# A change to a kernel

A Trainium2 kernel in raw Bass. Each change is traced through the code before it is run; then its result is given, and at the end why.

## The inputs

From the reference program:

~~~python
kernel_name = 'mk_sandwich_d1_jaxref_r8_5a1ea3'
~~~

The reference program's inputs, by name, type and shape:

~~~text
L0_attn_x: float32 [8, 512, 128]
L0_attn_ln_gamma: float32 [128]
L0_attn_ln_beta: float32 [128]
L0_attn_w_qkv: float32 [128, 3072]
L0_attn_w_out: float32 [1024, 128]
L0_ffn_centroids: float32 [8, 128]
L0_ffn_ln_g: float32 [8, 128]
L0_ffn_ln_b: float32 [8, 128]
L0_ffn_w1: float32 [8, 512, 128]
L0_ffn_b1: float32 [8, 512]
L0_ffn_w2: float32 [8, 128, 512]
L0_ffn_b2: float32 [8, 128]
~~~

## The kernel

This version passes the check below. Parts that the changes do not touch are left out, as marked.

~~~python
from contextlib import ExitStack
import numpy as np
import concourse.bass as bass
from concourse import mybir
F32 = mybir.dt.float32
F32R = mybir.dt.float32r
I32 = mybir.dt.int32
U32 = mybir.dt.uint32
ALU = mybir.AluOpType
ACT = mybir.ActivationFunctionType
AX = mybir.AxisListType
B, N, D = 8, 512, 128
H, DH = 16, 64
E, F = 8, 512
P = 128
EPS = 1e-5
SCALE = DH ** -0.5
NP = H // 2
PAIRS = B * NP
KT = N // P
TILES = B * KT
HALF = DH // 2
WC = 2 * P
FC = F // P
AHEAD = 5
BEHIND = 5
RING = 2 * KT
SLOTS = TILES + E - 1
CAP = B * N + P
ROWS = E * CAP + P
XH, XS, X1, ALPHA, REST, TOKEN, ROW = 0, D, 2 * D, 3 * D, 3 * D + 1, 3 * D + 2, 3 * D + 4
NO_TOKEN = 1 << 20
def sandwich_program(nc, x, wqk, wv, wo, rope, gb, cent_t, eg, eb, w1t, b1, w2t, b2, out):
    rows = nc.dram_tensor("rows", (ROWS, ROW), F32, kind="Internal").ap()
    den_row = nc.dram_tensor("den_row", (2, N), F32, kind="Internal").ap()
    rden_row = nc.dram_tensor("rden_row", (2, N), F32, kind="Internal").ap()
    ctx = ExitStack()
    with ctx:
        def sem(name):
            return ctx.enter_context(nc.semaphore(name))
        def keep(name, shape, dt=F32):
            return ctx.enter_context(nc.sbuf_tensor(name, shape, dt))
# ... lines 43 to 71 left out
        def at(name, shape, dt=F32):
            return attn.enter_context(nc.sbuf_tensor(name, shape, dt))
# ... lines 74 to 105 left out
        def ff(name, shape, dt=F32):
            return ffn.enter_context(nc.sbuf_tensor(name, shape, dt))
# ... lines 108 to 117 left out
        NB = 4
# ... lines 119 to 129 left out
        bank = [ctx.enter_context(nc.psum_tensor(f"bank{i}", [P, 512], F32)) for i in range(4)]
        st_ps = ctx.enter_context(nc.psum_tensor("st_ps", [P, 2, N], F32))
        mx_ps = ctx.enter_context(nc.psum_tensor("mx_ps", [P, 2, N], F32))
# ... lines 133 to 153 left out
        xt_in = sem("xt_in")
        wo_in = [sem("wo_in0"), sem("wo_in1")]
        qk_proj = sem("qk_proj")
# ... lines 157 to 195 left out
        q_route = sem("q_route")
        q_scat = sem("q_scat")
# ... lines 198 to 222 left out
        Q_STEPS = 15
        F_STEPS = 3
        def ge(eng, s, v):
            if isinstance(v, int) and v <= 0:
                return
            eng.wait_ge(s, v)
        def pairs(eng, body):
            body(0, True, False)
            body(1, True, False)
            with eng.Fori(2, BEHIND) as m:
                body(m, True, False)
            body(BEHIND, True, True)
            with eng.Fori(BEHIND + 1, TILES - AHEAD) as m:
                body(m, True, True)
            with eng.Fori(TILES - AHEAD, TILES - 2) as m:
                body(m, False, True)
            body(TILES - 2, False, True)
            body(TILES - 1, False, True)
        def m_is(m, value):
            return isinstance(m, int) and m == value
        def batch(m):
            return m // KT
        def slots(eng, step):
            def one(t, u):
                step(t, u % NB, lambda d: not isinstance(t, int) or 0 <= t + d < SLOTS)
# ... lines 248 to 255 left out
        def turn(t, u):
            return t // NB if isinstance(t, int) else (t - u) // NB
# ... lines 258 to 261 left out
        def _(sp):
            def load_x(T):
                ge(sp, p_v, 4 * T - 2)
                src = x_t[T] if isinstance(T, int) else x_t[bass.ds(T, 1)].rearrange("o p d -> p (o d)")
                sp.dma_start(xraw[:, :], src).then_inc(x_in, 16)
# ... lines 267 to 271 left out
            for T in range(1, AHEAD):
                load_x(T)
            def stage_qk(j, r, p):
                ge(sp, qk_proj, 2 * j - 2)
                sp.dma_start(wqk_st[:, r, :].bitcast(F32), wqk_all[:, p, :].bitcast(F32)).then_inc(qk_in[r], 16)
            def stage_v(j, r, p):
                ge(sp, v_proj, j - 1)
                sp.dma_start(wv_st[:, r, :], wv[p]).then_inc(wv_in[r], 16)
            def stage_out(j, r, p):
                ge(sp, out_mm, j - 1)
                sp.dma_start(wo_st[:, r, :], wo[p]).then_inc(wo_in[r], 16)
            def stage_x(m):
                ge(sp, v_proj, 2 * m)
                sp.wait_ge(p_xt, KT * batch(m) + KT)
                sp.dma_start(xt_st[:, :], xt[:, bass.ds(batch(m) % 2 * N, N)]).then_inc(xt_in, 16)
            def swap(j):
                sp.wait_ge(rope_read, 4 * j + 4)
                for q in range(4):
                    to, fr = q * HALF, (q ^ 1) * HALF
                    sp.dma_start(rope_w[to:to + HALF, :, :], rope_s[fr:fr + HALF, :, :]).then_inc(swap_in, 16)
            def den_spread(n):
                sp.wait_ge(den_copied, n + 1)
                for h in range(2):
                    sp.dma_start(den_row[h:h + 1, :], den_sb[h * DH:h * DH + 1, :]).then_inc(den_out, 16)
                sp.wait_ge(den_out, 32 * (n + 1))
                sp.dma_start(den8[:, :], den_row.rearrange("h (p c) -> (h p) c", c=8)).then_inc(den8_in, 16)
            def rden_spread(n):
                ge(sp, o_norm, n)
                sp.wait_ge(den_recip, n + 1)
                sp.dma_start(rden_row.rearrange("h (p c) -> (h p) c", c=8), rden8[:, :]).then_inc(rden_out, 16)
                sp.wait_ge(rden_out, 16 * (n + 1))
                for h in range(2):
                    sp.dma_start(rden[h * DH:(h + 1) * DH, :], rden_row[h:h + 1, :].to_broadcast([DH, N])).then_inc(rden_in, 16)
            def load_q(Q):
                ge(sp, q_scat, 16 * Q)
                sp.dma_start(pay[:, 0, X1:X1 + D], x_t[bass.ds(Q, 1)].rearrange("o p d -> p (o d)")).then_inc(q_in, 16)
            def body(m, prep, post):
                first = isinstance(m, int) and m == 0
                last = isinstance(m, int) and m == TILES - 1
                half = NP // 2
                for r in range(2):
                    n = 2 * m + r
                    if not r and prep:
                        load_x(m + AHEAD)
                    if not r and post:
                        load_q(m - BEHIND)
                    if not last:
                        swap(n + 2)
                    if not (first and not r):
                        den_spread(n - 1)
                    if r and not last:
                        stage_x(m + 1)
                    if not (isinstance(m, int) and m >= TILES - 2):
                        stage_qk(n + 4, r, (m + 2) % half * 2 + r)
                    if not first:
                        stage_out(n - 1, 1 - r, (m + r - 1) % half * 2 + 1 - r)
                    if not (last or m_is(m, TILES - 2) and r):
                        stage_v(n + 3, 1 - r, (m + 1 + r) % half * 2 + 1 - r)
                    if not (first and not r):
                        rden_spread(n - 1)
            for n in (0, 1):
                sp.wait_ge(s_whi, n + 1)
                sp.wait_ge(s_wlo, n + 1)
                stage_qk(n, n, n)
            stage_x(0)
            for n in (0, 1):
                stage_v(n, n, n)
                stage_out(n, n, n)
            swap(0)
            for n in (2, 3):
                sp.wait_ge(s_whi, NP)
                sp.wait_ge(s_wlo, NP)
                stage_qk(n, n - 2, n)
                if n == 2:
                    swap(1)
                    stage_v(2, 0, 2)
            sp.dma_start(w1s[:, :, :], w1t.rearrange("e d f -> d e f")).then_inc(s_ew, 16)
            sp.dma_start(w2s[:, :, :, :], w2t.rearrange("e (c p) d -> p e c d", p=P)).then_inc(s_ew, 16)
            sp.dma_start(egb[:, 0, :], eg).then_inc(s_ew, 16)
            sp.dma_start(egb[:, 1, :], eb).then_inc(s_ew, 16)
            sp.dma_start(cts[:, :], cent_t).then_inc(s_ew, 16)
            pairs(sp, body)
            den_spread(PAIRS - 1)
            stage_out(PAIRS - 1, 1, NP - 1)
            sp.wait_ge(q_scat, 16 * (TILES - BEHIND))
            for k in range(BEHIND):
                sp.dma_start(pay[:, k, X1:X1 + D], x_t[TILES - BEHIND + k]).then_inc(q_in, 16)
            rden_spread(PAIRS - 1)
            sp.wait_ge(out_read, PAIRS)
            sp.dma_start(b1s[:, :, :], b1.rearrange("(o e) f -> o e f", o=1).to_broadcast([P, E, F])).then_inc(s_eb, 16)
            sp.dma_start(b2s[:, :, :], b2.rearrange("(o e) f -> o e f", o=1).to_broadcast([P, E, D])).then_inc(s_eb, 16)
            sp.wait_ge(r_p, 2)
            sp.dma_start(rows[E * CAP:ROWS, :], fill[:, :]).then_inc(s_dummy, 16)
            sp.wait_ge(s_route, 1)
            sp.wait_ge(q_scat, 16 * TILES)
            sp.wait_ge(s_dummy, 16)
            sp.wait_ge(s_fill, 16 * E)
# ... lines 369 to 383 left out
        def _(pool):
            g = nc.gpsimd
            order = [0]
            def link(ins):
                order[0] += 1
                ins.then_inc(s_gc, 1)
                pool.wait_ge(s_gc, order[0])
            g.memset(ident[:, :], 0.0)
            g.memset(upper[:, :], 1.0)
# ... lines 393 to 411 left out
            def rstd(src, dst, stat, own, done, i):
                pool.wait_ge(stat, i + 1)
                g.tensor_tensor(dst, src, eps[:, :], ALU.add).then_inc(own, 1)
                pool.wait_ge(own, i + 1)
                g.tensor_tensor(dst, dst, minus_half[:, :], ALU.pow).then_inc(done, 1)
            def p_rs(T, i):
                rstd(pst[:, 7:8], prs[:, i:i + 1], p_stat, p_g, p_rstd, 2 * T + i)
            def q_rs(Q, i, k=0):
                rstd(stats[:, k, 7:8], rstd_q[:, k, 0:1], q_stat, q_g, q_rstd, Q * 3 + i)
            def low_x(T):
                pool.wait_ge(p_hi, T + 1)
                at_ = bass.ds(T % RING * P, P)
                g.tensor_tensor(xt_lo[:, at_], xt[:, at_], xt_hi[:, at_].bitcast(F32), ALU.subtract).then_inc(p_lo, 1)
            def low_weights(p):
                pool.wait_ge(s_whi, p + 1)
                g.tensor_tensor(wqk_all[:, p, WC:2 * WC], w_land[:, p, :], wqk_all[:, p, 0:WC].bitcast(F32),
                                ALU.subtract).then_inc(s_wlo, 1)
            for T in range(AHEAD):
                p_rs(T, 0)
                p_rs(T, 1)
                low_x(T)
                if T < 2:
                    low_weights(T)
            for p in range(2, NP):
                low_weights(p)
            def add_rope(j):
                pool.wait_ge(swap_in, 64 * (j + 1))
                ge(pool, hi_done, 6 * j)
                ge(pool, lo_done, 4 * j)
                g.tensor_tensor(roped[:, :, :], rope_c[:, :, :], rope_w[:, :, :], ALU.add).then_inc(rope_added, 1)
            def add_probs(n, r, kt, routed=None):
                if kt == 1:
                    ge(pool, den_mm, n - 1)
                else:
                    pool.wait_ge(pool_sum, 3 * n + kt - 1)
                if routed is not None:
                    pool.wait_ge(q_route, routed)
                pool.wait_ge(exp_done, 8 * n + 2 * kt + 2)
                first = probs[:, r, :, 0, :] if kt == 1 else psums[:, r, :, :]
                g.tensor_tensor(psums[:, r, :, :], first, probs[:, r, :, kt, :], ALU.add).then_inc(pool_sum, 1)
            def normalise(n, r):
                pool.wait_ge(rden_in, 32 * (n + 1))
                pool.wait_ge(o_copied, n + 1)
                ge(pool, out_mm, n)
                g.tensor_tensor(onorm[:, :], osb[:, r, :], rden[:, :], ALU.mult).then_inc(o_norm, 1)
            def scatter(k=0):
                g.indirect_dma_start(out=rows, out_offset=bass.IndirectOffsetOnAxis(ap=pos[:, k:k + 1], axis=0),
                                     in_=pay[:, k, :], in_offset=None).then_inc(q_scat, 16)
            def body(m, prep, post):
                first = isinstance(m, int) and m == 0
                last = isinstance(m, int) and m == TILES - 1
                T, Q = m + AHEAD, m - BEHIND
                for r in range(2):
                    n = 2 * m + r
                    if not r and prep:
                        p_rs(T, 0)
                    if not r and post:
                        q_rs(Q, 0)
                    if not first:
                        normalise(n - 2, r)
                    add_probs(n, r, 1)
                    if not r and post:
                        q_rs(Q, 1)
                    if not r and prep:
                        p_rs(T, 1)
                    if not last:
                        add_rope(n + 2)
                    add_probs(n, r, 2)
                    if r and prep:
                        low_x(T)
                    if not r and post:
                        q_rs(Q, 2)
                    add_probs(n, r, 3, Q + 1 if r and post else None)
                    if r and post:
                        scatter()
            add_rope(0)
            add_rope(1)
            pairs(pool, body)
            normalise(PAIRS - 2, 0)
            normalise(PAIRS - 1, 1)
            for i in range(3):
                for k in range(BEHIND):
                    pool.wait_ge(q_stat, 3 * (TILES - BEHIND) + i * BEHIND + k + 1)
                    g.tensor_tensor(rstd_q[:, k, 0:1], stats[:, k, 7:8], eps[:, :], ALU.add).then_inc(q_g, 1)
                    pool.wait_ge(q_g, 3 * (TILES - BEHIND) + i * BEHIND + k + 1)
                    g.tensor_tensor(rstd_q[:, k, 0:1], rstd_q[:, k, 0:1], minus_half[:, :], ALU.pow).then_inc(q_rstd, 1)
            for k in range(BEHIND):
                pool.wait_ge(q_route, TILES - BEHIND + k + 1)
                scatter(k)
            pool.wait_ge(out_read, PAIRS)
            g.memset(fill[:, :], 0.0).then_inc(r_p, 1)
            pool.wait_ge(r_p, 1)
            g.memset(fill[:, TOKEN:TOKEN + 1], float(NO_TOKEN)).then_inc(r_p, 1)
            pool.wait_ge(r_p, 2)
            pool.wait_ge(s_route, 1)
            for e in range(E):
                g.indirect_dma_start(out=rows, out_offset=bass.IndirectOffsetOnAxis(ap=fpos[:, e:e + 1], axis=0),
                                     in_=fill[:, :], in_offset=None).then_inc(s_fill, 16)
            def step(t, u, on):
                if on(-3):
                    pool.wait_ge(f_res, t - 2)
                    pool.wait_ge(f_tok, t - 2)
                if on(-1):
                    w = (u - 1) % NB
                    pool.wait_ge(f_stat, t)
                    g.tensor_tensor(frs[:, w, 0:1], fst[:, w, 7:8], eps[:, :], ALU.add).then_inc(f_g, 1)
                    pool.wait_ge(f_g, t)
                    g.tensor_tensor(frs[:, w, 0:1], frs[:, w, 0:1], minus_half[:, :], ALU.pow).then_inc(f_rstd, 1)
                if on(-3):
# ... lines 521 to 524 left out
                if on(-2):
                    w = (u - 2) % NB
                    pool.wait_ge(f_norm, t - 1)
                    g.tensor_tensor(ores[:, w, :], yrow[:, w, :], rest_in[:, w, X1 - XS:X1 - XS + D], ALU.add)\
                     .then_inc(f_res, 1)
            slots(pool, step)
        @block.scalar
        def _(act):
# ... lines 533 to 536 left out
            def high_x(T):
                act.wait_ge(p_xt, T + 1)
                at_ = bass.ds(T % RING * P, P)
                a.activation(xt_hi[:, at_], xt[:, at_], ACT.Copy).then_inc(p_hi, 1)
# ... lines 541 to 546 left out
            def copy_v(j, r):
                act.wait_ge(v_proj, j + 1)
                ge(act, av_done, j - 1)
                a.activation(vals[:, r].rearrange("p k d -> p (k d)"), scr0[:, :], ACT.Copy).then_inc(v_read, 1)
# ... lines 551 to 554 left out
            def copy_den(n):
                act.wait_ge(den_mm, n + 1)
                ge(act, den_out, 32 * n)
                a.activation(den_sb[:, :], aux_ps[:, :], ACT.Copy).then_inc(den_copied, 1)
            def split_q(j, r):
                act.wait_ge(rope_added, j + 1)
                ge(act, st_mm, 8 * (j - 1))
                for h in range(2):
                    src = roped[h * DH:(h + 1) * DH, 0, :]
                    a.activation(qq[0:DH, r, 0, h, :], src, ACT.Copy).then_inc(hi_done, 1)
                    a.activation(qq[DH:P, r, 0, h, :], src, ACT.Copy).then_inc(hi_done, 1)
            def split_k(j, r):
                for h in range(2):
                    half = slice(h * DH, (h + 1) * DH)
                    for c in range(2):
                        ins = a.activation(kk[half, r, c, h, :], roped[half, 1, :], ACT.Copy)
                    ins.then_inc(hi_done, 1)
            def exps(n, r, kt):
                for h in range(2):
                    act.wait_ge(st_mm, 8 * n + 2 * kt + h + 1)
                    if kt == 0 and h == 0:
                        ge(act, av_done, n - 1)
                        ge(act, pool_sum, 3 * (n - 1))
                    a.activation(probs[:, r, h, kt, :], st_ps[:, h, :], ACT.Exp, scale=SCALE).then_inc(exp_done, 1)
            def exp_alpha(Q, k=0):
                act.wait_ge(q_mx, Q + 1)
                a.activation(rt[:, k, 1:2], rt[:, k, 0:1], ACT.Exp, scale=-1.0).then_inc(q_ea, 1)
            def body(m, prep, post):
                first = isinstance(m, int) and m == 0
                last = isinstance(m, int) and m == TILES - 1
                for r in range(2):
                    n = 2 * m + r
                    more = not (last and r)
                    if not (first and not r):
                        copy_o(n - 1, 1 - r)
                    exps(n, r, 0)
                    if not (first and not r):
                        copy_den(n - 1)
                    exps(n, r, 1)
                    if more:
                        copy_v(n + 1, 1 - r)
                    if r and prep:
                        high_x(m + AHEAD)
                    exps(n, r, 2)
                    exps(n, r, 3)
                    if not last:
                        split_q(n + 2, r)
                        split_k(n + 2, r)
                    if r and post:
                        exp_alpha(m - BEHIND)
            split_q(0, 0)
            split_k(0, 0)
            copy_v(0, 0)
            split_q(1, 1)
            split_k(1, 1)
            pairs(act, body)
            copy_o(PAIRS - 1, 1)
            copy_den(PAIRS - 1)
            for k in range(BEHIND):
                exp_alpha(TILES - BEHIND + k, k)
            def step(t, u, on):
                if on(0):
# ... lines 617 to 621 left out
        def _(dve):
            v = nc.vector
            def stat(src, st, own):
                v.bn_stats(st[:, 0:6], src).then_inc(own, 1)
            def aggregate(st, done):
                v.bn_aggr(st[:, 6:8], st[:, 0:6]).then_inc(done, 1)
            def p_first(T):
                dve.wait_ge(x_in, 16 * (T + 1))
                ge(dve, p_rstd, 2 * T)
                stat(xraw[:, :], pst, p_v)
            def p_second(T):
                dve.wait_ge(p_rstd, 2 * T + 1)
                v.tensor_scalar(xn[:, 0, :], xraw[:, :], pst[:, 6:7], prs[:, 0:1], ALU.subtract, ALU.mult).then_inc(p_v, 1)
                dve.wait_ge(p_v, 4 * T + 2)
                stat(xn[:, 0, :], pst, p_v)
            def p_stats(T, i):
                dve.wait_ge(p_v, 4 * T + 1 + 2 * i)
            def p_mean():
                aggregate(pst, p_stat)
            def p_third(T):
                dve.wait_ge(p_rstd, 2 * T + 2)
                ge(dve, p_tr, T)
                v.tensor_scalar(xn[:, 1, :], xn[:, 0, :], pst[:, 6:7], prs[:, 1:2], ALU.subtract, ALU.mult).then_inc(p_v, 1)
            def p_fourth(T, m):
                dve.wait_ge(p_tr, T + 1)
                if m is not None:
                    dve.wait_ge(qk_proj, 4 * m + 4)
                    dve.wait_ge(xt_in, 16 * (m + 1))
                v.tensor_scalar(xt[:, bass.ds(T % RING * P, P)], aux_ps[:, 0:P], gbs[:, 0:1], gbs[:, 1:2],
                                ALU.mult, ALU.add).then_inc(p_xt, 1)
            for r in range(2):
                v.memset(kk[DH:P, r, 1, 0, :].bitcast(F32), 0.0)
                v.memset(kk[0:DH, r, 1, 1, :].bitcast(F32), 0.0).then_inc(s_clear, 1)
            v.memset(acc[:, :, :], 0.0).then_inc(s_clear, 1)
            dve.wait_ge(s_clear, 3)
            for r in range(2):
                v.memset(kk[DH:DH + KT, r, 1, 0, :].bitcast(F32), 1.0)
                v.memset(kk[0:KT, r, 1, 1, :].bitcast(F32), 1.0).then_inc(s_clear, 1)
            dve.wait_ge(s_const, 32)
            dve.wait_ge(s_gconst, 1)
            for T in range(AHEAD):
                p_first(T)
                p_stats(T, 0)
# ... lines 665 to 668 left out
                p_third(T)
                p_fourth(T, None)
            def rope_products(j, t):
                dve.wait_ge(qk_proj, 2 * j + t + 1)
                ge(dve, rope_added, j)
                ge(dve, swap_in, 64 * j)
                ps = (scr0, scr1)[t]
                v.tensor_tensor(rope_s[:, t, :], ps[:, :], cs[:, 1, :], ALU.mult).then_inc(rope_read, 1)
                v.tensor_tensor(rope_c[:, t, :], ps[:, :], cs[:, 0, :], ALU.mult).then_inc(rope_read, 1)
            def lay_max(j, r):
                dve.wait_ge(t_done, j + 1)
                ge(dve, st_mm, 8 * (j - 1))
                for h, half in ((0, slice(DH, P)), (1, slice(0, DH))):
                    v.tensor_tensor(qq[half, r, 1, h, :].rearrange("p (k n) -> p k n", k=KT),
                                    aux_ps[half, 0:P].rearrange("p (o n) -> p o n", o=1).to_broadcast([DH, KT, P]),
                                    cs[half, 2, :].rearrange("p (k n) -> p k n", k=KT), ALU.mult)\
                     .then_inc(mask_done, 1)
            def low_parts(j, r):
                dve.wait_ge(hi_done, 6 * j + 4)
                ge(dve, st_mm, 8 * (j - 1))
                for h in range(2):
                    half = slice(h * DH, (h + 1) * DH)
                    v.tensor_tensor(qq[half, r, 1, h, :], roped[half, 0, :], qq[half, r, 0, h, :].bitcast(F32),
                                    ALU.subtract).then_inc(lo_done, 1)
                dve.wait_ge(hi_done, 6 * j + 6)
                for h in range(2):
                    half = slice(h * DH, (h + 1) * DH)
                    under = slice((1 - h) * DH, (2 - h) * DH)
                    v.tensor_tensor(kk[under, r, 0, h, :], roped[half, 1, :], kk[half, r, 0, h, :].bitcast(F32),
                                    ALU.subtract).then_inc(lo_done, 1)
            def maxima(j, i):
                if i == 0:
                    ge(dve, t_done, j)
                dve.wait_ge(max_mm, 8 * j + i + 1)
                column = i % 2 * DH + i // 2
                v.tensor_reduce(mxp[:, column:column + 1], mx_ps[:, i % 2, :], AX.X, ALU.max).then_inc(max_read, 1)
            def recip(n):
                dve.wait_ge(den8_in, 16 * (n + 1))
                ge(dve, rden_out, 16 * n)
                v.reciprocal(rden8[:, :], den8[:, :]).then_inc(den_recip, 1)
            def add_out(n, b):
                dve.wait_ge(out_mm, n + 1)
                ge(dve, out_read, n)
                here = acc[:, :, :].rearrange("p t d -> p (t d)")[:, bass.ds(b % 2 * N, N)]
                v.tensor_tensor(here, here, scr1[:, :], ALU.add).then_inc(out_read, 1)
            def q_tile(Q, k, at_, num):
# ... lines 715 to 718 left out
                def mine(i, ins):
                    ins.then_inc(q_v, 1)
                    dve.wait_ge(q_v, at_(i))
                def stats_of(i):
                    dve.wait_ge(q_v, at_((1, 5, 6)[i]))
                def mean():
                    aggregate(st, q_stat)
                def a0(added):
                    dve.wait_ge(out_read, added)
                    ge(dve, q_scat, 16 * Q if k == 0 else 16 * (TILES - BEHIND))
                    stat(here, st, q_v)
                def a1():
                    dve.wait_ge(q_rstd, num(0) + 1)
                    mine(2, v.tensor_scalar(tm, here, st[:, 6:7], rs, ALU.subtract, ALU.mult))
                    dve.wait_ge(q_in, 16 * (Q + 1) if k == 0 and not isinstance(Q, int) or k == 0 and Q < TILES - BEHIND else 16 * TILES)
                    v.tensor_tensor(xa, xa, tm, ALU.add).then_inc(q_v, 1)
                    v.tensor_copy(here, nothing[:, :]).then_inc(q_v, 1)
                    dve.wait_ge(q_v, at_(4))
                    stat(xa, st, q_v)
                def a2():
                    dve.wait_ge(q_rstd, num(1) + 1)
                    ge(dve, q_xst, Q if k == 0 else 0)
                    v.tensor_scalar(xb, xa, st[:, 6:7], rs, ALU.subtract, ALU.mult).then_inc(q_xs, 1)
                    dve.wait_ge(q_xs, Q + 1)
                    stat(xb, st, q_v)
# ... lines 744 to 746 left out
                def copy_xs(transposed):
                    dve.wait_ge(q_xst, transposed)
                    v.tensor_copy(xst[:, k, :], aux_ps[:, 0:P]).then_inc(q_xsc, 1)
                def expert(c, ready):
                    dve.wait_ge(q_aff, ready)
                    af = aux_ps[:, c:c + E]
                    v.tensor_reduce(rt[:, k, 0:1], af, AX.X, ALU.max).then_inc(q_mx, 1)
                    dve.wait_ge(q_mx, Q + 1)
                    mine(8, v.tensor_scalar(ra[:, k, 0, :], af, rt[:, k, 0:1], float(2 * E), ALU.is_lt, ALU.mult))
                    mine(9, v.tensor_tensor(ra[:, k, 0, :], ra[:, k, 0, :], iota8[:, :], ALU.add))
                    mine(10, v.tensor_reduce(rt[:, k, 2:3], ra[:, k, 0, :], AX.X, ALU.min))
                    v.tensor_scalar(oh[:, k, :], iota8[:, :], rt[:, k, 2:3], None, ALU.is_equal).then_inc(q_oh, 1)
                def place(c, ready):
                    dve.wait_ge(q_ea, Q + 1)
                    mine(11, v.tensor_scalar(rt[:, k, 3:4], rt[:, k, 1:2], 1.0, None, ALU.add))
                    mine(12, v.reciprocal(pay[:, k, ALPHA:ALPHA + 1], rt[:, k, 3:4]))
                    v.tensor_scalar(pay[:, k, REST:REST + 1], pay[:, k, ALPHA:ALPHA + 1], -1.0, 1.0, ALU.mult, ALU.add)
                    v.tensor_copy(pay[:, k, TOKEN:TOKEN + 2], token[:, 0:1].to_broadcast([P, 2]))
                    dve.wait_ge(q_rank, ready)
                    mine(13, v.tensor_tensor(ra[:, k, 0, :], base[:, :], aux_ps[:, c:c + E], ALU.add))
                    v.tensor_tensor(base[:, :], base[:, :], aux_ps[:, c + E:c + 2 * E], ALU.add)
                    v.tensor_scalar(token[:, :], token[:, :], float(P), None, ALU.add)
                    mine(14, v.tensor_tensor(ra[:, k, 1, :], ra[:, k, 0, :], oh[:, k, :], ALU.mult))
                    mine(15, v.tensor_reduce(rt[:, k, 4:5], ra[:, k, 1, :], AX.X, ALU.add))
                    v.tensor_copy(pos[:, k:k + 1], rt[:, k, 4:5]).then_inc(q_route, 1)
                return a0, a1, a2, a3, copy_xs, expert, place, stats_of, mean
            def body(m, prep, post):
                first = isinstance(m, int) and m == 0
                last = isinstance(m, int) and m == TILES - 1
                T, Q = m + AHEAD, m - BEHIND
                if post:
                    a0, a1, a2, a3, copy_xs, expert, place, stats_of, mean = q_tile(
                        Q, 0, lambda i: Q * Q_STEPS + i, lambda i: Q * 3 + i)
                n, r = 2 * m, 0
                def both(i, between):
                    if prep and i < 2:
                        p_stats(T, i)
                    if post:
                        stats_of(i)
                    between()
                    if prep and i < 2:
                        p_mean()
                    if post:
                        mean()
                lay_max(n, r)
                if not last:
                    rope_products(n + 2, 0)
                    rope_products(n + 2, 1)
                maxima(n + 1, 0)
                maxima(n + 1, 1)
                if not first:
                    recip(n - 1)
                if prep:
                    p_first(T)
                if post:
                    a0(2 * m - 2)
                both(0, lambda: maxima(n + 1, 2))
                maxima(n + 1, 3)
                if post:
                    a1()
                if prep:
                    p_second(T)
                both(1, lambda: maxima(n + 1, 4))
                maxima(n + 1, 5)
                if post:
                    a2()
                if prep:
                    p_third(T)
                both(2, lambda: maxima(n + 1, 6))
                if not first:
                    add_out(n - 2, batch(m - 1))
                maxima(n + 1, 7)
                if not last:
                    low_parts(n + 2, r)
                if post:
                    a3()
                n, r = 2 * m + 1, 1
                lay_max(n, r)
                if not last:
                    rope_products(n + 2, 0)
                    rope_products(n + 2, 1)
                    maxima(n + 1, 0)
                    maxima(n + 1, 1)
                recip(n - 1)
                if prep:
                    p_fourth(T, m)
                if not last:
                    maxima(n + 1, 2)
                if post:
                    copy_xs(Q + 1)
                if not last:
                    maxima(n + 1, 3)
                    maxima(n + 1, 4)
                if post:
                    expert(0, Q + 1)
                if not last:
                    maxima(n + 1, 5)
                if not first:
                    add_out(n - 2, batch(m - 1))
                if not last:
                    maxima(n + 1, 6)
                if post:
                    place(0, Q + 1)
                if not last:
                    maxima(n + 1, 7)
                    low_parts(n + 2, r)
            rope_products(0, 0)
            rope_products(0, 1)
            low_parts(0, 0)
            rope_products(1, 0)
            rope_products(1, 1)
            for i in range(2 * KT):
                maxima(0, i)
            low_parts(1, 1)
            pairs(dve, body)
            recip(PAIRS - 1)
            add_out(PAIRS - 2, B - 1)
            add_out(PAIRS - 1, B - 1)
            done = TILES - BEHIND
            tiles = [q_tile(done + k, k, lambda i, k=k: done * Q_STEPS + AT[i][k], lambda i, k=k: done * 3 + i * BEHIND + k)
                     for k in range(BEHIND)]
            AT, count = {}, 0
            for part_ in ((1,), (2, 3, 4, 5), (6,), (7,), (8, 9, 10), (11, 12, 13, 14, 15)):
                for k in range(BEHIND):
# ... lines 871 to 873 left out
            for i in range(3):
                for t in tiles:
                    t[i](PAIRS) if i == 0 else t[i]()
                for t in tiles:
                    t[7](i)
# ... lines 879 to 892 left out
            def over(ap, n):
                return ap.rearrange("p (e o) -> p e o", o=1).to_broadcast([P, ap.shape[-1], n])
            def under(ap, n):
                return ap.rearrange("p (o e) -> p o e", o=1).to_broadcast([P, n, ap.shape[-1]])
            dve.wait_ge(q_route, TILES)
            link(v.tensor_tensor(ex[:, 0, :], base[:, :], first_row[:, :], ALU.subtract))
            link(v.tensor_tensor(cmp[:, :, :], over(ex[:, 0, :], TILES), under(iota128[:, :], E), ALU.is_gt))
# ... lines 900 to 922 left out
            v.tensor_copy(tdest[:, :], sl[:, 3, :])
            v.tensor_scalar(fpos[:, :], base[:, :], part[:, 0:1], None, ALU.add).then_inc(s_route, 1)
            dve.wait_ge(s_route, 1)
            dve.wait_ge(s_eb, 32)
            def which(t):
                return dve.value_load(texp[0:1, bass.ds(t, 1)], min_val=0, max_val=E - 1)
# ... lines 929 to 977 left out
        def _(pe):
            t_ = nc.tensor
            def p_turn(T):
                pe.wait_ge(p_v, 4 * T + 4)
                t_.transpose(aux_ps[:, 0:P], xn[:, 1, :], ident[:, :]).then_inc(p_tr, 1)
# ... lines 983 to 989 left out
            def project(r, b, kind):
# ... lines 991 to 994 left out
                t_.matmul(ps[:, :], qk_cols(r, 0, kind), xt_hi[:, cols], start=False, stop=True)\
                  .then_inc(qk_proj, 1)
            def project_q(j, half, r, b):
                pe.wait_ge(qk_in[r], 16 * (half + 1))
                pe.wait_ge(p_lo, KT * b + KT)
                ge(pe, v_read, j - 1)
                ge(pe, rope_read, 4 * j - 2)
                project(r, b, 0)
            def project_k(j, r, b):
                ge(pe, out_read, j - 4)
                ge(pe, rope_read, 4 * j)
                project(r, b, 1)
            def project_v(j, half, r, reads, staged):
                pe.wait_ge(rope_read, reads)
                ge(pe, v_read, j)
                pe.wait_ge(wv_in[r], 16 * (half + 1))
                pe.wait_ge(xt_in, 16 * staged)
                for k in range(KT):
                    ins = t_.matmul(scr0[:, k * P:(k + 1) * P], xt_st[:, k * P:(k + 1) * P], wv_st[:, r, :],
                                    start=True, stop=True)
                ins.then_inc(v_proj, 1)
            def max_scores(j, r, i):
                if i == 0:
                    pe.wait_ge(hi_done, 6 * j + 6)
                    pe.wait_ge(lo_done, 4 * j + 4)
                ge(pe, max_read, 8 * j + i - 1)
                qt, h = i // 2, 1 - i % 2
                t_.matmul(mx_ps[:, i % 2, :], qq[:, r, 0, h, qt * P:(qt + 1) * P], kk[:, r, 0, h, :],
                          start=True, stop=True).then_inc(max_mm, 1)
            def turn_max(j):
                pe.wait_ge(max_read, 8 * j + 8)
                ge(pe, den_copied, j - 1)
                t_.transpose(aux_ps[:, 0:P], mxp[:, :], ident[:, :]).then_inc(t_done, 1)
            def scores(n, r, kt):
                if kt == 0:
                    pe.wait_ge(mask_done, 2 * n + 2)
                for h in range(2):
                    ge(pe, exp_done, 8 * n + 2 * kt + h - 1)
                    ks = slice(kt * P, (kt + 1) * P)
                    t_.matmul(st_ps[:, h, :], kk[:, r, 0, h, ks], qq[:, r, 0, h, :], start=True, stop=False)
                    t_.matmul(st_ps[:, h, :], kk[:, r, 1, h, ks], qq[:, r, 1, h, :], start=False, stop=True)\
                      .then_inc(st_mm, 1)
            def weigh(n, r, kt):
                if kt == 0:
                    pe.wait_ge(v_read, n + 1)
                    ge(pe, o_copied, n)
                pe.wait_ge(exp_done, 8 * n + 2 * kt + 2)
                for h in range(2):
                    ins = t_.matmul(o_ps[h * DH:(h + 1) * DH, :], vals[:, r, kt, h * DH:(h + 1) * DH],
                                    probs[:, r, h, kt, :], start=(kt == 0), stop=(kt == KT - 1))
                if kt == KT - 1:
                    ins.then_inc(av_done, 1)
            def denominators(n, r, laid):
                pe.wait_ge(mask_done, laid)
                pe.wait_ge(pool_sum, 3 * n + 3)
                for h in range(2):
                    ins = t_.matmul(aux_ps[h * DH:(h + 1) * DH, :], ones[:, 0:DH], psums[:, r, h, :], start=True, stop=True)
                ins.then_inc(den_mm, 1)
            def project_out(n, half, r, reads):
                pe.wait_ge(o_norm, n + 1)
                pe.wait_ge(wo_in[r], 16 * (half + 1))
                pe.wait_ge(rope_read, reads)
                ge(pe, out_read, n)
                for k in range(KT):
                    ins = t_.matmul(scr1[:, k * P:(k + 1) * P], onorm[:, k * P:(k + 1) * P], wo_st[:, r, :],
                                    start=True, stop=True)
                ins.then_inc(out_mm, 1)
            def q_turn(Q, k=0):
                pe.wait_ge(q_xs, Q + 1)
                t_.transpose(aux_ps[:, 0:P], pay[:, k, XS:XS + D], ident[:, :]).then_inc(q_xst, 1)
            def q_affinity(Q, k=0, c=0):
                pe.wait_ge(q_xsc, Q + 1)
                t_.matmul(aux_ps[:, c:c + E], xst[:, k, :], cts[:, :], start=True, stop=True).then_inc(q_aff, 1)
            def q_ranks(Q):
                pe.wait_ge(q_oh, Q + 1)
                t_.matmul(aux_ps[:, 0:E], upper[:, :], oh[:, 0, :], start=True, stop=True)
                t_.matmul(aux_ps[:, E:2 * E], ones[:, :], oh[:, 0, :], start=True, stop=True).then_inc(q_rank, 1)
            def body(m, prep, post):
                first = isinstance(m, int) and m == 0
                last = isinstance(m, int) and m == TILES - 1
                T, Q = m + AHEAD, m - BEHIND
                for r in range(2):
                    n = 2 * m + r
                    more = not (last and r)
                    def maxi(*which_):
                        if more:
                            for i in which_:
                                max_scores(n + 1, 1 - r, i)
                    if not r and not first:
                        if post and not m_is(m, BEHIND):
                            pe.wait_ge(q_route, Q)
                        pe.wait_ge(p_xt, T if prep else TILES)
                    turn_max(n)
                    if not last:
                        project_q(n + 2, m + 1, r, batch(m + 1))
                        project_k(n + 2, r, batch(m + 1))
                    maxi(0, 1)
                    scores(n, r, 0)
                    if not (first and not r):
                        denominators(n - 1, 1 - r, 2 * n + 2)
                    maxi(2)
                    scores(n, r, 1)
                    if r and prep:
                        pe.wait_ge(den_copied, n)
                        p_turn(T)
                    weigh(n, r, 0)
                    maxi(3)
                    if r and post:
                        pe.wait_ge(den_copied, n)
                        if prep:
                            pe.wait_ge(p_xt, T + 1)
                        q_turn(Q)
                    if more:
                        project_v(n + 1, m + r, 1 - r, PAIRS * 4 if last else 4 * n + 10, m + r + 1)
                    scores(n, r, 2)
                    weigh(n, r, 1)
                    maxi(4)
                    if r and post:
                        q_affinity(Q)
                    scores(n, r, 3)
                    weigh(n, r, 2)
                    maxi(5)
                    if not first:
                        project_out(n - 2, m - 1, r, PAIRS * 4 if last else 4 * n + 12)
                    maxi(6)
                    weigh(n, r, 3)
                    if r and post:
                        q_ranks(Q)
                    maxi(7)
            dve_ready = 5
            pe.wait_ge(s_clear, dve_ready)
            project_q(0, 0, 0, 0)
            project_k(0, 0, 0)
            project_q(1, 0, 1, 0)
            project_k(1, 1, 0)
            project_v(0, 0, 0, 6, 1)
            for i in range(2 * KT):
                max_scores(0, 0, i)
            pairs(pe, body)
            end = PAIRS - 1
            pe.wait_ge(q_route, TILES - BEHIND)
            denominators(end, 1, 2 * PAIRS)
            project_out(end - 1, TILES - 1, 0, 4 * PAIRS)
            project_out(end, TILES - 1, 1, 4 * PAIRS)
            pe.wait_ge(den_copied, PAIRS)
            done = TILES - BEHIND
            for k in range(BEHIND):
                ge(pe, q_xsc, done + k)
# ... lines 1143 to 1153 left out
            def which(t):
                return pe.value_load(texp[0:1, bass.ds(t, 1)], min_val=0, max_val=E - 1)
# ... lines 1156 to 1182 left out
def rope_constants():
# ... lines 1184 to 1188 left out
    tables[0] = np.tile(cos, (4, 1))
# ... lines 1190 to 1194 left out
def kernel(L0_attn_x, L0_attn_ln_gamma, L0_attn_ln_beta, L0_attn_w_qkv, L0_attn_w_out, L0_ffn_centroids,
# ... lines 1196 to 1216 left out
    args = [nc.dram_tensor(k, a.shape, mybir.dt.from_np(a.dtype), kind="ExternalInput").ap() for k, a in arrays.items()]
    args.append(nc.dram_tensor("out", (B, N, D), F32, kind="ExternalOutput").ap())
# ... lines 1219 to 1221 left out
~~~

## The check

Each version is built for the chip and then run in the instruction-level simulator with its race detector on. The run must end, and the outputs must be finite and agree with the reference within bounds. A version can fail by a data race, a semaphore race, a deadlock, NaN or inf, wrong values, a read of memory that it has not written, or a refusal by the build. The simulator fills memory that was never written with NaN and refuses most reads of bytes that still belong to an earlier tile.

## Change 1, to the kernel above

~~~diff
--- before.py
+++ after.py
@@ -22,7 +22,7 @@
 HALF = DH // 2
 WC = 2 * P
 FC = F // P
-AHEAD = 5
+AHEAD = 6
 BEHIND = 5
 RING = 2 * KT
 SLOTS = TILES + E - 1
@@ -315,20 +315,20 @@
                         load_x(m + AHEAD)
                     if not r and post:
                         load_q(m - BEHIND)
-                    if not last:
-                        swap(n + 2)
+                    if not m_is(m, TILES - 2) and not last:
+                        stage_qk(n + 4, r, (m + 2) % half * 2 + r)
+                    if r and not last:
+                        stage_x(m + 1)
                     if not (first and not r):
                         den_spread(n - 1)
-                    if r and not last:
-                        stage_x(m + 1)
-                    if not (isinstance(m, int) and m >= TILES - 2):
-                        stage_qk(n + 4, r, (m + 2) % half * 2 + r)
+                    if not (last or m_is(m, TILES - 2) and r):
+                        stage_v(n + 3, 1 - r, (m + 1 + r) % half * 2 + 1 - r)
                     if not first:
                         stage_out(n - 1, 1 - r, (m + r - 1) % half * 2 + 1 - r)
-                    if not (last or m_is(m, TILES - 2) and r):
-                        stage_v(n + 3, 1 - r, (m + 1 + r) % half * 2 + 1 - r)
                     if not (first and not r):
                         rden_spread(n - 1)
+                    if not (last or m_is(m, TILES - 2) and r):
+                        swap(n + 3)
             for n in (0, 1):
                 sp.wait_ge(s_whi, n + 1)
                 sp.wait_ge(s_wlo, n + 1)
@@ -345,6 +345,7 @@
                 if n == 2:
                     swap(1)
                     stage_v(2, 0, 2)
+            swap(2)
             sp.dma_start(w1s[:, :, :], w1t.rearrange("e d f -> d e f")).then_inc(s_ew, 16)
             sp.dma_start(w2s[:, :, :, :], w2t.rearrange("e (c p) d -> p e c d", p=P)).then_inc(s_ew, 16)
             sp.dma_start(egb[:, 0, :], eg).then_inc(s_ew, 16)
@@ -463,30 +464,33 @@
                 T, Q = m + AHEAD, m - BEHIND
                 for r in range(2):
                     n = 2 * m + r
+                    if not first:
+                        normalise(n - 2, r)
+                    if not last:
+                        add_rope(n + 2)
                     if not r and prep:
                         p_rs(T, 0)
                     if not r and post:
                         q_rs(Q, 0)
-                    if not first:
-                        normalise(n - 2, r)
-                    add_probs(n, r, 1)
+                    scattered = not r and post and not m_is(m, BEHIND)
+                    add_probs(n, r, 1, Q if scattered else None)
+                    if scattered:
+                        scatter()
                     if not r and post:
                         q_rs(Q, 1)
                     if not r and prep:
                         p_rs(T, 1)
-                    if not last:
-                        add_rope(n + 2)
-                    add_probs(n, r, 2)
                     if r and prep:
                         low_x(T)
+                    add_probs(n, r, 2)
                     if not r and post:
                         q_rs(Q, 2)
-                    add_probs(n, r, 3, Q + 1 if r and post else None)
-                    if r and post:
-                        scatter()
+                    add_probs(n, r, 3)
             add_rope(0)
             add_rope(1)
             pairs(pool, body)
+            pool.wait_ge(q_route, TILES - BEHIND)
+            scatter()
             normalise(PAIRS - 2, 0)
             normalise(PAIRS - 1, 1)
             for i in range(3):
@@ -590,18 +594,18 @@
                     exps(n, r, 0)
                     if not (first and not r):
                         copy_den(n - 1)
-                    exps(n, r, 1)
                     if more:
                         copy_v(n + 1, 1 - r)
+                    exps(n, r, 1)
                     if r and prep:
                         high_x(m + AHEAD)
                     exps(n, r, 2)
                     exps(n, r, 3)
+                    if r and post:
+                        exp_alpha(m - BEHIND)
                     if not last:
                         split_q(n + 2, r)
                         split_k(n + 2, r)
-                    if r and post:
-                        exp_alpha(m - BEHIND)
             split_q(0, 0)
             split_k(0, 0)
             copy_v(0, 0)
@@ -645,8 +649,8 @@
             def p_fourth(T, m):
                 dve.wait_ge(p_tr, T + 1)
                 if m is not None:
-                    dve.wait_ge(qk_proj, 4 * m + 4)
-                    dve.wait_ge(xt_in, 16 * (m + 1))
+                    dve.wait_ge(qk_proj, 4 * m + 8)
+                    dve.wait_ge(xt_in, 16 * (m + 2))
                 v.tensor_scalar(xt[:, bass.ds(T % RING * P, P)], aux_ps[:, 0:P], gbs[:, 0:1], gbs[:, 1:2],
                                 ALU.mult, ALU.add).then_inc(p_xt, 1)
             for r in range(2):
@@ -789,32 +793,33 @@
                     if post:
                         mean()
                 lay_max(n, r)
-                if not last:
-                    rope_products(n + 2, 0)
-                    rope_products(n + 2, 1)
                 maxima(n + 1, 0)
-                maxima(n + 1, 1)
-                if not first:
-                    recip(n - 1)
                 if prep:
                     p_first(T)
                 if post:
                     a0(2 * m - 2)
-                both(0, lambda: maxima(n + 1, 2))
+                both(0, lambda: maxima(n + 1, 1))
+                maxima(n + 1, 2)
+                if not first:
+                    add_out(n - 2, batch(m - 1))
                 maxima(n + 1, 3)
                 if post:
                     a1()
                 if prep:
                     p_second(T)
                 both(1, lambda: maxima(n + 1, 4))
+                if not first:
+                    recip(n - 1)
                 maxima(n + 1, 5)
+                if not last:
+                    rope_products(n + 3, 0)
                 if post:
                     a2()
                 if prep:
                     p_third(T)
                 both(2, lambda: maxima(n + 1, 6))
-                if not first:
-                    add_out(n - 2, batch(m - 1))
+                if not last:
+                    rope_products(n + 3, 1)
                 maxima(n + 1, 7)
                 if not last:
                     low_parts(n + 2, r)
@@ -823,15 +828,14 @@
                 n, r = 2 * m + 1, 1
                 lay_max(n, r)
                 if not last:
-                    rope_products(n + 2, 0)
-                    rope_products(n + 2, 1)
                     maxima(n + 1, 0)
                     maxima(n + 1, 1)
-                recip(n - 1)
                 if prep:
                     p_fourth(T, m)
                 if not last:
                     maxima(n + 1, 2)
+                if not first:
+                    add_out(n - 2, batch(m - 1))
                 if post:
                     copy_xs(Q + 1)
                 if not last:
@@ -839,17 +843,18 @@
                     maxima(n + 1, 4)
                 if post:
                     expert(0, Q + 1)
+                recip(n - 1)
                 if not last:
                     maxima(n + 1, 5)
-                if not first:
-                    add_out(n - 2, batch(m - 1))
-                if not last:
+                    if not m_is(m, TILES - 2):
+                        rope_products(n + 3, 0)
                     maxima(n + 1, 6)
+                    if not m_is(m, TILES - 2):
+                        rope_products(n + 3, 1)
+                    maxima(n + 1, 7)
+                    low_parts(n + 2, r)
                 if post:
                     place(0, Q + 1)
-                if not last:
-                    maxima(n + 1, 7)
-                    low_parts(n + 2, r)
             rope_products(0, 0)
             rope_products(0, 1)
             low_parts(0, 0)
@@ -858,6 +863,8 @@
             for i in range(2 * KT):
                 maxima(0, i)
             low_parts(1, 1)
+            rope_products(2, 0)
+            rope_products(2, 1)
             pairs(dve, body)
             recip(PAIRS - 1)
             add_out(PAIRS - 2, B - 1)
@@ -1085,10 +1092,9 @@
                             pe.wait_ge(q_route, Q)
                         pe.wait_ge(p_xt, T if prep else TILES)
                     turn_max(n)
-                    if not last:
-                        project_q(n + 2, m + 1, r, batch(m + 1))
-                        project_k(n + 2, r, batch(m + 1))
                     maxi(0, 1)
+                    if more:
+                        project_v(n + 1, m + r, 1 - r, PAIRS * 4 if last else 4 * n + 10, m + r + 1)
                     scores(n, r, 0)
                     if not (first and not r):
                         denominators(n - 1, 1 - r, 2 * n + 2)
@@ -1098,29 +1104,32 @@
                         pe.wait_ge(den_copied, n)
                         p_turn(T)
                     weigh(n, r, 0)
+                    if not first:
+                        project_out(n - 2, m - 1, r, PAIRS * 4 if last else 4 * n + 12)
                     maxi(3)
+                    scores(n, r, 2)
                     if r and post:
                         pe.wait_ge(den_copied, n)
                         if prep:
                             pe.wait_ge(p_xt, T + 1)
                         q_turn(Q)
-                    if more:
-                        project_v(n + 1, m + r, 1 - r, PAIRS * 4 if last else 4 * n + 10, m + r + 1)
-                    scores(n, r, 2)
                     weigh(n, r, 1)
                     maxi(4)
+                    scores(n, r, 3)
                     if r and post:
                         q_affinity(Q)
-                    scores(n, r, 3)
                     weigh(n, r, 2)
                     maxi(5)
-                    if not first:
-                        project_out(n - 2, m - 1, r, PAIRS * 4 if last else 4 * n + 12)
+                    later = not (last or m_is(m, TILES - 2) and r)
+                    if later:
+                        project_q(n + 3, m + 1 + r, 1 - r, batch(m + 1 + r))
                     maxi(6)
+                    if later:
+                        project_k(n + 3, 1 - r, batch(m + 1 + r))
                     weigh(n, r, 3)
+                    maxi(7)
                     if r and post:
                         q_ranks(Q)
-                    maxi(7)
             dve_ready = 5
             pe.wait_ge(s_clear, dve_ready)
             project_q(0, 0, 0, 0)
@@ -1130,6 +1139,8 @@
             project_v(0, 0, 0, 6, 1)
             for i in range(2 * KT):
                 max_scores(0, 0, i)
+            project_q(2, 1, 0, 0)
+            project_k(2, 0, 0)
             pairs(pe, body)
             end = PAIRS - 1
             pe.wait_ge(q_route, TILES - BEHIND)
~~~

### Trace

1. The diff, in order.
- AHEAD 5 to 6: peel points of `pairs`, prologue tile counts, T = m+6, ring xt/xt_hi/xt_lo.
- SP body: stage_qk and stage_x first, stage_v before stage_out, swap(n+3) last; swap(2) in the prologue. Touches wqk_st, xt_st, wv_st, rope_w.
- Pool body: normalise and add_rope first; scatter moves from the end of half r=1 of its own body to half r=0 of the next body, after add_probs(n, r, 1, Q); one scatter after the loop. Touches pay, pos, rows, q_scat, q_route.
- ACT body: copy_v before exps 1; exp_alpha before the splits.
- DVE p_fourth: waits qk_proj 4m+8 and xt_in 16(m+2).
- DVE body: rope_products(n+3), add_out and recip moved, place last; rope_products(2) in the prologue.
- PE body: project_v early, project_out earlier, project_q/k(n+3) late, q_ranks after maxi(7); projections of pair 2 in the prologue.

2. Ring with AHEAD 6. Body m writes tile m+6 over tile m-2 (RING = 8). In the worst case m-2 = 4b, and the batch's last pair is 8b+7 = 2m+3. `qk_proj >= 4*m+8` means pairs 0..2m+3, exactly enough. stage_x(m+1) is the last staging of that batch, and `xt_in >= 16*(m+2)` covers it. Can those counts arrive? The projection of pair 2m+3 is in PE half r=0, before p_turn(T), and stage_x(m+1) needs v_proj 2m+2, given by project_v(2m+1) in the same half. Closed.

3. Input of the earlier projections. project_q(n+3) with r=1 belongs to tile m+2; at m=2 it needs p_lo 8. The prologue gives 6, and bodies 0 and 1 give 8. Closed.

4. PSUM scr0. project_v(n+1) follows project_q(n+2) of the previous half; `rope_read >= 4*n+10` is pairs 0..n+1 whole plus the two t=0 products of n+2. project_q(n+3) waits v_read n+2 and rope_read 4n+10. At m=0 the first is 10, supplied by rope_products(2, 0) in the DVE prologue. Closed.

5. PSUM scr1. project_out(n-2) waits rope_read 4n+12 (pairs through n+2). project_k(n+3) waits out_read n-1, which add_out(n-2) gives. Is add_out reached on DVE before rope_products(n+3, 1) wants that k? In both halves add_out stands earlier. For the last bodies PAIRS*4 or 4n+12 = 4*PAIRS at n = PAIRS-3 holds. Closed.

6. rope buffers. swap(j) overwrites rope_w that add_rope(j-1) reads. It waits rope_read 4j+4, whose increments follow `ge(dve, rope_added, j)`, so add_rope(j-1) has completed. rope_s is guarded by swap_in 64j. Prologue: swap(2) waits 12, and rope_products(2) needs rope_added 2 from Pool's add_rope(1). Closed.

7. Staging. stage_qk(n+4) waits qk_proj 2n+6, pairs through n+2, the last user of slot r; stage_v(n+3) waits v_proj n+2, given early in PE half n. Both precede anything in the next half. Closed.

8. ACT. exp_alpha waits q_mx from expert, and DVE reaches low_parts, which needs the later splits, only after expert. expert needs q_aff, which PE issues after scores 3; scores 3 needs exps 2, before exp_alpha. place now waits q_ea and q_rank after low_parts. No cycle there.

9. Delayed scatter. Question: who waits on q_scat, and for how many? DVE a0, not touched: `ge(dve, q_scat, 16 * Q if k == 0 else ...)`. SP load_q, not touched: `ge(sp, q_scat, 16 * Q)`. Both want the scatters of tiles 0..Q-1 finished in body m = Q+5. Before the change, scatter of Q-1 closed Pool's body m-1. Now it is in Pool's body m, r=0.

10. Trip m=5 by hand, Q=0. a0 waits q_scat 0, skipped. Pool: m_is(5, BEHIND) makes `scattered` False; q_rs(0, 0..2) take q_stat 1, 2, 3. No scatter is issued. q_scat = 0, q_route reaches 1 through place.

11. Trip m=6, Q=1, T=12, n=12, the first trip of Fori(BEHIND+1, TILES-AHEAD). DVE: lay_max(12), maxima(13, 0), p_first(12), then a0, which waits q_scat >= 16. Only after a0 comes `both(0, ...)`, with p_mean() and mean(), that is p_stat 25 and q_stat 4.

12. Pool in the same trip: normalise(10, 0), add_rope(14), then p_rs(12, 0): `pool.wait_ge(stat, i + 1)` is p_stat >= 2*12+0+1 = 25. Increments so far: two per tile for tiles 0..11, 24. Next, q_rs(1, 0) waits q_stat >= 1*3+0+1 = 4 with 3 present. Only behind these two stand `add_probs(n, r, 1, Q if scattered else None)` and `scatter()`.

13. Is there another source for any of these? q_scat is incremented only in scatter(). p_stat comes from p_mean on DVE and q_stat from mean on DVE, both behind a0. Some lines of q_tile, and DVE prologue lines within 665 to 668, are left out. The printed a0 and mean show the waits and increments of the tile path, and the prologue cannot supply tile 12's aggregation. Thus DVE waits for Pool's scatter 0, and Pool waits for DVE's aggregation of tile 12. Each engine takes its own queue in order, and the Trainium skill describes VectorE's queue as strict FIFO; the Pool wait likewise stands before its scatter. The cycle does not depend on timing.

14. The others follow: SP stops at load_q(1) on q_scat 16 and cannot stage further; PE stops at a later max_scores for lack of max_read; ACT runs dry. SP's block alone is not part of the cycle, since load_x(12) stands before load_q.

15. Remaining place: the scatter after the loop waits q_route 27 and would issue the 27th scatter (tiles 0..26), so totals fit `q_scat >= 16*(TILES - BEHIND)`. pay and pos would be safe if a0 could pass, because a0 itself keeps the rewriting of pay behind the scatter. That protecting wait is what closes the cycle.

16. Weighing. Ring, PSUM, rope and staging counts all close, so no data fault is seen before body 6. The certain fault is the Pool/DVE cycle in body 6: a0 needs scatter 0, while scatter 0 stands behind p_rs(12, 0) and q_rs(1, 0), which need what follows a0. The forecast is a hang.

Verdict before the run: it deadlocks (chance of passing: 2 in 100).

### Result

The version deadlocked.

~~~text
DeadlockException: Deadlock detected!
simulate(): machine quiescent with 10 timeline(s) still parked — deadlock:
  Core 0: DVE waits for PL, PL waits for DVE.
  The program has branches, so an instruction said to be still to come may never run.
  Core 0: DVE is stuck at I-9785 (FusedRegOps, just before kernel.py:629): q_scat (Sem172) is 0 and must be >= 16. PL I-1835 (DMACopy, kernel.py:459) would add 16, but comes 9 instructions after I-1812, where PL is stuck; 9 more instructions would add to it.
  Core 0: PL is stuck at I-1812 (TensorTensor, kernel.py:415): p_stat (Sem117) is 24 and must be >= 25. DVE I-4210 (BNStatsAggregate, kernel.py:631) would add 1, but comes 6 instructions after I-9785, where DVE is stuck; 1 more instruction would add to it.
  Core 0: SP is stuck at I-9627 (FusedRegOps, just before kernel.py:307): q_scat (Sem172) is 0 and must be >= 16. PL I-1835 (DMACopy, kernel.py:459) would add 16, but comes 9 instructions after I-1812, where PL is stuck; 9 more instructions would add to it.
  Core 0: PE is stuck at I-7585 (Matmult, kernel.py:1029): max_read (Sem140) is 105 and must be >= 106. DVE I-4167 (TensorRed
~~~

## Trying a fix

Steps 11 to 13 found this fault: DVE at I-9785 has `q_scat` 0 against 16, and Pool at I-1812 has `p_stat` 24 against 25. The repair must issue the previous tile's scatter before `p_rs(T, 0)` and `q_rs(Q, 0)`; moving `a0` would lose its guard.

~~~diff
--- before.py
+++ after.py
@@ -469,12 +469,12 @@
                     if not last:
                         add_rope(n + 2)
+                    if not r and post and not m_is(m, BEHIND):
+                        pool.wait_ge(q_route, Q)
+                        scatter()
                     if not r and prep:
                         p_rs(T, 0)
                     if not r and post:
                         q_rs(Q, 0)
-                    scattered = not r and post and not m_is(m, BEHIND)
-                    add_probs(n, r, 1, Q if scattered else None)
-                    if scattered:
-                        scatter()
+                    add_probs(n, r, 1)
                     if not r and post:
                         q_rs(Q, 1)
~~~

The scatter now needs only `place` of the previous body, `normalise(n - 2, 0)` and `add_rope(n + 2)`, whose inputs all come from the previous body, before `a0`. The count stays 27: 26 in the loop and one after it. `load_q` still follows the scatter. The remaining risk is a second fault, past body 6 or in the short last bodies, that the deadlock hid; the printed counts there close. Chance of passing: 80 in 100.

The patched version passed the check.

The pass bears out the cycle and its cure; the patched version was not run on a chip. The scatter stays in the next body. Given up is its delay behind `add_probs(n, r, 1)`: Pool waits for `q_route` before `p_rs` and `q_rs`. The "must issue" above the patch goes too far: by the printed lines, moving only `a0`'s `q_scat` wait to the head of `a1` also breaks the cycle, with the wait still ahead of the writes of `tm`, `xa` and `place`, though no run tested it.

## Why change 1 failed

The deciding rule is in the code: a wait cannot end when the increment it still needs stands, on another in-order engine, behind a wait for an increment that the waiter gives only after its own wait. Before the change, the scatter closed Pool's previous body, ahead of `p_rs` and `q_rs`, so `a0` could pass. A chip would likely hang too, since the waits are in the program; not run there.

The trace in hindsight. The forecast of a hang was right, and steps 11 to 13 decided it. Step 15 names only `a0` as the guard of pay, but `load_q` keeps its own `q_scat` wait, and `a1` waits `q_in` before it adds into `xa`; whether `tm` lies in pay rests on left-out aliases. The deadlock came too early for the first run to test the later bodies; the patched version ran through them and passed, which agrees with the closings on the ring, rope, staging and PSUM counts.

To carry over. When a change delays an incrementing instruction on an in-order engine, list every wait now standing before it, and check whether the increments those waits need lie, directly or through further waits, behind another engine's wait for that same delayed increment.
